# A change to a kernel

A Trainium2 kernel in Tile for eight cores. Each change is traced through the code before it is run; then its result is given, and at the end why.

## The inputs

From the reference program:

~~~python
kernel_name = 'mk_prb_d1_jaxref_r8_79b53e'
~~~

The reference program's inputs, by name, type and shape, before any split over the cores:

~~~text
L0_attn_x: bfloat16 [8, 256, 128]
L0_attn_norm_g: bfloat16 [128]
L0_attn_norm_b: bfloat16 [128]
L0_attn_Wq: bfloat16 [128, 1024]
L0_attn_Wkv: bfloat16 [128, 2048]
L0_attn_q_scale: bfloat16 [64]
L0_attn_k_scale: bfloat16 [64]
L0_attn_null_kv: bfloat16 [16, 4, 64]
L0_attn_Wout: bfloat16 [1024, 128]
L0_ffn_sg_w: bfloat16 [256, 128]
L0_ffn_su_w: bfloat16 [256, 128]
L0_ffn_sd_w: bfloat16 [128, 256]
L0_ffn_router_w: bfloat16 [8, 128]
L0_ffn_routing_bias: bfloat16 [8]
L0_ffn_wg: bfloat16 [8, 256, 128]
L0_ffn_wu: bfloat16 [8, 256, 128]
L0_ffn_wd: bfloat16 [8, 128, 256]
~~~

## The kernel

This version passes the check below. Lines that stand in the diff are not repeated here, as marked.

~~~python
import math
import concourse.tile as tile
from concourse import bass, mybir
from concourse.kernels.custom_comms.mesh import tile_mesh_allgather_device
F32 = mybir.dt.float32
BF16 = mybir.dt.bfloat16
U16 = mybir.dt.uint16
ALU = mybir.AluOpType
ACT = mybir.ActivationFunctionType
AX = mybir.AxisListType
H, DH = 16, 64
EPS = 1e-5
def input_shard_spec():
    return {"L0_attn_x": (("core_a", "core_b", "hbm"), None, None)}
# ... lines 15 to 20 stand in the diff
    out = outs[0]
    x = ins["L0_attn_x"]
    sl = _slopes()
    dram_w = nc.dram_tensor("w_rows", [16, 128], BF16)
    with (
# ... lines 26 to 115 stand in the diff
        mv = wp.tile([128, 2, 2], F32, name="mv")
        for t in range(2):
            nc.vector.bn_stats(st[:, t, :], x_sb[:, t, :])
        for t in range(2):
            nc.vector.bn_aggr(mv[:, t, :], st[:, t, :])
        vv = wp.tile([128, 2, 2], F32, name="vv")
        nc.vector.tensor_scalar(vv[:, 0, :], mv[:, :, 1], 1.0 + EPS, EPS * EPS, op0=ALU.mult, op1=ALU.add)
        nc.vector.tensor_scalar(vv[:, 1, :], mv[:, :, 1], EPS, None, op0=ALU.add)
# ... lines 124 to 270 stand in the diff
                        nc.tensor.matmul(po[:, h - h0, :], pr[:, h, c : c + 128], va[:, v, h, :], start=False,
                                         stop=(v, c) == blocks[-1], skip_group_check=True)
                rl = rp.tile([128, 16], F32, name="rl")
# ... lines 274 to 385 stand in the diff
        for r in range(8):
            eng = nc.sync if r % 2 == 0 else nc.scalar
            eng.dma_start(out=out[r].rearrange("(t p) d -> p t d", p=128),
                          in_=every[:, r, :].rearrange("p (t d) -> p t d", t=2))
~~~

## The check

Each version is built for the chip and then run in the instruction-level simulator with its race detector on. The run must end, and the outputs must be finite and agree with the reference within bounds. A version can fail by a data race, a semaphore race, a deadlock, NaN or inf, wrong values, a read of memory that it has not written, or a refusal by the build. The simulator fills memory that was never written with NaN and refuses most reads of bytes that still belong to an earlier tile. Tile gives a tile its slot at its first write; tiles of one tag take their slots in the order in which the code first writes them, while other ready work may be reordered; a deadlock over slots is found when the kernel is built. The race detector takes semaphore waits and drains, with what follows from them, as order. Queue order serves between TensorE's matmuls and transposes, except in the row-tile case below; on another engine it does not order a compute instruction's write after an earlier compute instruction's read, whatever the distance. It also counts as data races, when nothing orders them, two engines on one PSUM bank and 32-partition quadrant, reads included; two matmuls from different row tiles of one tiling mode into one bank and quadrant; and two Pool instructions in which different Q7 cores both read or both write the same 16 partitions, the cores being counted from each operand's start partition. A wait on an engine's compute instruction covers its earlier compute instructions. Most reads of SBUF or PSUM bytes last written under another tensor's name are refused, padding included.

## Change 1, to the kernel above

~~~diff
--- before.py
+++ after.py
@@ -15,6 +15,8 @@
 def _slopes():
     start = 2.0 ** (-(2.0 ** (-(math.log2(H) - 3))))
     return [start * start**i for i in range(H)]
+ET = mybir.EngineType
+ORDERED = {ET.PE, ET.Activation, ET.DVE, ET.Pool, ET.SP}
 CEN = (64.0, 165.0)
 def kernel(tc, ins, outs):
     nc = tc.nc
@@ -26,90 +28,78 @@
         tc.sbuf_pool(name="const", bufs=1) as cp,
         tc.sbuf_pool(name="work", bufs=1) as wp,
         tc.sbuf_pool(name="rot", bufs=3) as rp,
-        tc.psum_pool(name="pss", bufs=4) as pss,
-        tc.psum_pool(name="psv", bufs=2) as psv,
-        tc.psum_pool(name="psm", bufs=2) as psm,
+        tc.psum_pool(name="ps", bufs=8) as ps,
         nc.allow_low_precision("bf16 operands for the tensor engine"),
+        tc.manual_schedule(engines=ORDERED),
     ):
-        def S(shape=(128, 512), dt=F32):
-            return pss.tile(list(shape), dt, name="s", tag="s")
-        def V(shape=(128, 512), dt=F32):
-            return psv.tile(list(shape), dt, name="v", tag="v")
-        def M(shape=(128, 512), dt=F32):
-            return psm.tile(list(shape), dt, name="m", tag="m")
+        def P(shape=(128, 512), dt=F32):
+            return ps.tile(list(shape), dt, name="p", tag="p")
         x_sb = wp.tile([128, 2, 128], BF16, name="x_sb")
         nc.sync.dma_start(out=x_sb[:], in_=x[0].rearrange("(t p) d -> p t d", p=128))
         nc.scalar.preload_act_table_set("natural_log_exp_and_others")
-        wq = wp.tile([128, 1024], BF16, name="wq")
-        nc.scalar.dma_start(out=wq[:], in_=ins["L0_attn_Wq"][:, :])
-        wk = wp.tile([128, 1024], BF16, name="wk")
-        nc.sync.dma_start(out=wk[:], in_=ins["L0_attn_Wkv"][:, 0:1024])
+        rw = wp.tile([8, 128], BF16, name="rw")
+        nc.scalar.dma_start(out=rw[:], in_=ins["L0_ffn_router_w"][:, :])
         gb = wp.tile([128, 2], BF16, name="gb")
         nc.scalar.dma_start(out=gb[:, 0:1], in_=ins["L0_attn_norm_g"][:].unsqueeze(1))
         nc.scalar.dma_start(out=gb[:, 1:2], in_=ins["L0_attn_norm_b"][:].unsqueeze(1))
+        wq = wp.tile([128, 1024], BF16, name="wq")
+        wk = wp.tile([128, 1024], BF16, name="wk")
         wv = wp.tile([128, 1024], BF16, name="wv")
+        nc.sync.dma_start(out=wq[:], in_=ins["L0_attn_Wq"][:, :])
+        nc.sync.dma_start(out=wk[:], in_=ins["L0_attn_Wkv"][:, 0:1024])
         nc.sync.dma_start(out=wv[:], in_=ins["L0_attn_Wkv"][:, 1024:2048])
-        qks = wp.tile([32, 2, 64], BF16, name="qks")
-        nc.gpsimd.dma_start(out=qks[:, 0, :], in_=ins["L0_attn_q_scale"][:].partition_broadcast(32))
-        nc.gpsimd.dma_start(out=qks[:, 1, :], in_=ins["L0_attn_k_scale"][:].partition_broadcast(32))
+        rb = wp.tile([128, 8], BF16, name="rb")
+        nc.scalar.dma_start(out=rb[:], in_=ins["L0_ffn_routing_bias"][:].partition_broadcast(128))
+        qks = wp.tile([64, 2, 64], BF16, name="qks")
+        nc.sync.dma_start(out=qks[:, 0, :], in_=ins["L0_attn_q_scale"][:].partition_broadcast(64))
+        nc.sync.dma_start(out=qks[:, 1, :], in_=ins["L0_attn_k_scale"][:].partition_broadcast(64))
         nul = wp.tile([32, 128], BF16, name="nul")
-        nc.gpsimd.dma_start(
+        nc.sync.dma_start(
             out=nul[:], in_=ins["L0_attn_null_kv"][:, :, :].rearrange("h (n c) d -> (h n) (c d)", n=2)
         )
-        rw = wp.tile([8, 128], BF16, name="rw")
-        nc.gpsimd.dma_start(out=rw[:], in_=ins["L0_ffn_router_w"][:, :])
-        rb = wp.tile([128, 8], BF16, name="rb")
-        nc.gpsimd.dma_start(out=rb[:], in_=ins["L0_ffn_routing_bias"][:].partition_broadcast(128))
         wgT = wp.tile([128, 1, 2304], BF16, name="wgT")
         wuT = wp.tile([128, 1, 2304], BF16, name="wuT")
         wdT = wp.tile([128, 2, 1152], BF16, name="wdT")
+        wo = wp.tile([128, 8, 128], BF16, name="wo")
         for dst, wname, sname in ((wgT, "L0_ffn_wg", "L0_ffn_sg_w"), (wuT, "L0_ffn_wu", "L0_ffn_su_w")):
             nc.sync.dma_start_transpose(dst[:, :, 0:256], ins[sname][:, :])
             nc.sync.dma_start_transpose(dst[:, :, 256:2304], ins[wname].rearrange("e i h -> (e i) h"))
-        nc.sync.dma_start_transpose(wdT[:, :, 0:128], ins["L0_ffn_sd_w"][:, :])
-        nc.sync.dma_start_transpose(wdT[:, :, 128:1152], ins["L0_ffn_wd"].rearrange("e h i -> (e h) i"))
-        wo = wp.tile([128, 8, 128], BF16, name="wo")
-        nc.sync.dma_start(out=wo[:], in_=ins["L0_attn_Wout"].rearrange("(j p) d -> p j d", p=128))
         zz = cp.tile([128, 512], BF16, name="zz")
         nc.vector.memset(zz[:], 0.0)
-        pz = V()
-        for _ in range(9):
+        idb = cp.tile([128, 128], BF16, name="idb")
+        nc.gpsimd.affine_select(
+            out=idb[:], in_=zz[:, 0:128], compare_op=ALU.not_equal, fill=1.0, base=0,
+            pattern=[[-1, 128]], channel_multiplier=1,
+        )
+        pz = P()
+        for _ in range(8):
             nc.tensor.matmul(pz[:], zz[:, 0:128], zz[:], start=True, stop=True)
-        idb = cp.tile([128, 128], BF16, name="idb")
-        idf = cp.tile([128, 128], F32, name="idf")
-        for t in (idb, idf):
-            nc.gpsimd.memset(t[:], 0.0)
-            nc.gpsimd.affine_select(
-                out=t[:], in_=t[:], compare_op=ALU.not_equal, fill=1.0, base=0,
-                pattern=[[-1, 128]], channel_multiplier=1,
-            )
+        one = cp.tile([128, 128], BF16, name="one")
+        nc.vector.memset(one[:], 1.0)
         ones = cp.tile([128, 4, 32], BF16, name="ones")
         nc.vector.memset(ones[:], 0.0)
         for jj in range(4):
             for a in range(2):
                 nc.vector.memset(ones[a * 64 : (a + 1) * 64, jj, 2 * jj + a : 2 * jj + a + 1], 1.0)
-        sel = cp.tile([64, 8, 64], BF16, name="sel")
-        nc.gpsimd.memset(sel[:], 0.0)
-        for b in (0, 32):
-            nc.gpsimd.affine_select(
-                out=sel[b : b + 32], in_=sel[b : b + 32], compare_op=ALU.not_equal, fill=2.0**8.5, base=0,
-                pattern=[[-1, 8], [0, 64]], channel_multiplier=1,
-            )
-        nc.gpsimd.tensor_tensor(qks[:, 0, :], qks[:, 0, :], qks[:, 1, :], op=ALU.mult)
-        nc.gpsimd.tensor_scalar(qks[:, 0, :], qks[:, 0, :], 8.0, None, op0=ALU.mult)
-        nc.gpsimd.tensor_tensor(sel[0:32], sel[0:32], qks[:, 0:1, :].to_broadcast([32, 8, 64]), op=ALU.mult)
         slo = cp.tile([128, 16], F32, name="slo")
         for h in range(H):
-            nc.gpsimd.memset(slo[:, h : h + 1], sl[h])
-        pos = cp.tile([128, 3], F32, name="pos")
-        nc.gpsimd.iota(pos[:], pattern=[[0, 3]], base=0, channel_multiplier=1,
-                       allow_small_or_imprecise_dtypes=True)
+            nc.vector.memset(slo[:, h : h + 1], sl[h])
+        pos = cp.tile([128, 4], F32, name="pos")
+        for v, off in enumerate((-CEN[0], -CEN[1], 128.0 - CEN[1])):
+            nc.gpsimd.iota(pos[:, v : v + 1], pattern=[[0, 1]], base=int(off), channel_multiplier=1,
+                           allow_small_or_imprecise_dtypes=True)
+        nc.vector.memset(pos[:, 3:4], CEN[0] - CEN[1])
+        prow = cp.tile([128, 1], F32, name="prow")
+        for b in range(4):
+            nc.gpsimd.iota(prow[32 * b : 32 * (b + 1)], pattern=[[0, 1]], base=0, channel_multiplier=1,
+                           allow_small_or_imprecise_dtypes=True)
+        io = cp.tile([128, 8], F32, name="io")
+        nc.gpsimd.iota(io[:], pattern=[[1, 8]], base=0, channel_multiplier=0, allow_small_or_imprecise_dtypes=True)
         arg = cp.tile([128, 4, 16], F32, name="arg")
-        for v, off in enumerate((-CEN[0], -CEN[1], 128.0 - CEN[1])):
-            nc.gpsimd.tensor_scalar(arg[:, v, :], slo[:], pos[:, v : v + 1], None, op0=ALU.mult)
-            nc.vector.scalar_tensor_tensor(out=arg[:, v, :], in0=slo[:], scalar=off, in1=arg[:, v, :],
-                                           op0=ALU.mult, op1=ALU.add)
-        nc.gpsimd.tensor_scalar(arg[:, 3, :], slo[:], CEN[0] - CEN[1], None, op0=ALU.mult)
+        nc.vector.tensor_tensor(arg[:], pos[:].unsqueeze(2).to_broadcast([128, 4, 16]),
+                                slo[:].unsqueeze(1).to_broadcast([128, 4, 16]), op=ALU.mult)
+        ind = cp.tile([128, 8], BF16, name="ind")
+        nc.vector.tensor_scalar(ind[:], io[:], prow[:], 2.0**8.5, op0=ALU.is_equal, op1=ALU.mult)
         av = cp.tile([128, 4, 16], BF16, name="av")
         nc.scalar.activation(av[:], arg[:], ACT.Exp)
         st = wp.tile([128, 2, 6], F32, name="st")
@@ -124,147 +114,218 @@
         nc.scalar.activation(vv[:], vv[:], ACT.Ln)
         rs = wp.tile([128, 2, 2], F32, name="rs")
         nc.scalar.activation(rs[:], vv[:], ACT.Exp, scale=-0.5)
+        pxr = P((128, 2, 256), BF16)
+        nc.tensor.transpose(pxr[:, 1, 0:8], rw[:], idb[0:8, 0:8])
+        for t in range(2):
+            nc.tensor.transpose(pxr[:, 0, t * 128 : (t + 1) * 128], x_sb[:, t, :], idb[:])
+        xr = wp.tile([128, 2, 256], BF16, name="xr")
+        nc.scalar.copy(xr[:, 0, :], pxr[:, 0, :])
+        nc.scalar.copy(xr[:, 1, 0:8], pxr[:, 1, 0:8])
+        gbf = wp.tile([128, 2], F32, name="gbf")
+        nc.scalar.copy(gbf[:], gb[:])
+        pl = P((128, 3, 8))
+        nc.tensor.matmul(pl[:, 2, :], one[:], xr[:, 1, 0:8], start=True, stop=True)
+        for t in range(2):
+            nc.tensor.matmul(pl[:, t, :], xr[:, 0, t * 128 : (t + 1) * 128], xr[:, 1, 0:8], start=False, stop=True,
+                             skip_group_check=True)
         xqn = wp.tile([128, 2, 2, 128], BF16, name="xqn")
-        for t in range(2):
-            nc.vector.tensor_scalar(xqn[:, 0, t, :], x_sb[:, t, :], mv[:, t, 0:1], rs[:, 0, t : t + 1],
-                                    op0=ALU.subtract, op1=ALU.mult)
-        for t in range(2):
-            nc.vector.tensor_scalar(xqn[:, 1, t, :], x_sb[:, t, :], mv[:, t, 0:1], rs[:, 1, t : t + 1],
-                                    op0=ALU.subtract, op1=ALU.mult)
-        gbf = wp.tile([128, 2], F32, name="gbf")
-        nc.vector.tensor_copy(gbf[:], gb[:])
+        for c in range(2):
+            for t in range(2):
+                nc.vector.tensor_scalar(xqn[:, c, t, :], x_sb[:, t, :], mv[:, t, 0:1], rs[:, c, t : t + 1],
+                                        op0=ALU.subtract, op1=ALU.mult)
         xqT = wp.tile([128, 256], BF16, name="xqT")
         xnT = wp.tile([128, 256], BF16, name="xnT")
-        pt = M((128, 2, 256), BF16)
+        pt = P((128, 2, 256), BF16)
         for c in range(2):
             for t in range(2):
                 nc.tensor.transpose(pt[:, c, t * 128 : (t + 1) * 128], xqn[:, c, t, :], idb[:])
         nc.vector.tensor_scalar(xqT[:], pt[:, 0, :], gbf[:, 0:1], gbf[:, 1:2], op0=ALU.mult, op1=ALU.add)
         nc.scalar.copy(xnT[:], pt[:, 1, :])
-        xn = wp.tile([128, 2, 128], F32, name="xn")
-        for t in range(2):
-            nc.gpsimd.tensor_scalar(xn[:, t, :], x_sb[:, t, :], mv[:, t, 0:1], rs[:, 1, t : t + 1],
-                                    op0=ALU.subtract, op1=ALU.mult)
+        rsum = wp.tile([128, 8], F32, name="rsum")
+        nl = wp.tile([128, 2, 8], F32, name="nl")
+        nc.vector.tensor_copy(rsum[:], pl[:, 2, :])
+        for t in range(2):
+            nc.vector.scalar_tensor_tensor(out=nl[:, t, :], in0=rsum[:], scalar=mv[:, t, 0:1], in1=pl[:, t, :],
+                                           op0=ALU.mult, op1=ALU.subtract)
+        for t in range(2):
+            nc.vector.scalar_tensor_tensor(out=nl[:, t, :], in0=nl[:, t, :], scalar=rs[:, 1, t : t + 1], in1=rb[:],
+                                           op0=ALU.mult, op1=ALU.subtract)
+        prob = wp.tile([128, 2, 8], F32, name="prob")
+        mx = wp.tile([128, 2, 8], F32, name="mx")
+        mi = wp.tile([128, 2, 8], U16, name="mi")
+        mf = wp.tile([128, 2, 2], F32, name="mf")
+        sm = wp.tile([128, 2], F32, name="sm")
+        tp = wp.tile([128, 2, 2], F32, name="tp")
+        wr = wp.tile([128, 2, 2, 8], F32, name="wr")
+        wt = wp.tile([128, 2, 8], BF16, name="wt")
+        wrow = wp.tile([16, 128], BF16, name="wrow")
+        wb = wp.tile([128, 2, 8, 128], BF16, name="wb")
+        def router_a():
+            nc.scalar.activation(nl[:], nl[:], ACT.Exp)
+        def router_b():
+            nc.vector.tensor_scalar(nl[:], nl[:], 1.0, None, op0=ALU.add)
+            nc.vector.reciprocal(prob[:], nl[:])
+            for t in range(2):
+                nc.vector.max_with_indices(mx[:, t, :], mi[:, t, :], prob[:, t, :])
+        def router_c():
+            nc.gpsimd.tensor_copy(mf[:], mi[:, :, 0:2])
+            nc.gpsimd.tensor_tensor(sm[:], mx[:, :, 0], mx[:, :, 1], op=ALU.add)
+            nc.vector.reciprocal(sm[:], sm[:])
+            nc.vector.tensor_tensor(tp[:], mx[:, :, 0:2], sm[:].unsqueeze(2).to_broadcast([128, 2, 2]), op=ALU.mult)
+        def router_d():
+            for t in range(2):
+                for k in range(2):
+                    nc.vector.tensor_scalar(wr[:, t, k, :], io[:], mf[:, t, k : k + 1], tp[:, t, k : k + 1],
+                                            op0=ALU.is_equal, op1=ALU.mult)
+            nc.gpsimd.tensor_tensor(wt[:], wr[:, :, 0, :], wr[:, :, 1, :], op=ALU.add)
+        def router_e():
+            pw = P((16, 128), BF16)
+            nc.tensor.transpose(pw[:], wt[:].rearrange("p t e -> p (t e)"), idb[:])
+            nc.vector.tensor_copy(wrow[:], pw[:])
+            nc.sync.dma_start(out=dram_w[:, :], in_=wrow[:])
+            nc.sync.dma_start(out=wb[:].rearrange("p t e n -> p (t e n)"),
+                              in_=dram_w[:, :].rearrange("a b -> (a b)").partition_broadcast(128))
+            nc.sync.dma_start_transpose(wdT[:, :, 0:128], ins["L0_ffn_sd_w"][:, :])
+            nc.sync.dma_start_transpose(wdT[:, :, 128:1152], ins["L0_ffn_wd"].rearrange("e h i -> (e h) i"))
+            nc.sync.dma_start(out=wo[:], in_=ins["L0_attn_Wout"].rearrange("(j p) d -> p j d", p=128))
+        xw = wp.tile([128, 8, 256], BF16, name="xw")
+        def weigh(e0, e1, eng):
+            eng.tensor_tensor(
+                xw[:, e0:e1, :].rearrange("p e (t n) -> p e t n", t=2),
+                wb[:, :, e0:e1, :].rearrange("p t e n -> p e t n"),
+                xnT[:].rearrange("p (t n) -> p t n", t=2).unsqueeze(1).to_broadcast([128, e1 - e0, 2, 128]),
+                op=ALU.mult,
+            )
+        sel = cp.tile([128, 8, 64], BF16, name="sel")
         raw = {n: wp.tile([128, 8, 256], BF16, name=n + "raw") for n in "qk"}
         hat = {n: wp.tile([128, 8, 256], BF16, name=n + "hat") for n in "qk"}
         sqs = {n: wp.tile([128, 8, 256], BF16, name=n + "sq") for n in "qk"}
         qh, kh = hat["q"], hat["k"]
-        def project(half):
-            for g in (2 * half, 2 * half + 1):
-                s = slice(2 * g, 2 * g + 2)
-                for n, w, src in (("q", wq, xqT), ("k", wk, xnT)):
-                    p = S((128, 2, 256)) if half == 0 else M((128, 2, 256))
-                    for j in (2 * g, 2 * g + 1):
-                        nc.tensor.matmul(p[:, j % 2, :], w[:, j * 128 : (j + 1) * 128], src[:], start=True, stop=True)
-                    nc.scalar.copy(raw[n][:, s, :], p[:])
-                    eng = nc.gpsimd if (n == "k" and g % 2 == 0) else nc.vector
-                    eng.tensor_tensor(sqs[n][:, s, :], raw[n][:, s, :], raw[n][:, s, :], op=ALU.mult)
+        def project(g):
+            out_p = []
+            for w, src in ((wq, xqT), (wk, xnT)):
+                p = P((128, 2, 256))
+                for j in (2 * g, 2 * g + 1):
+                    nc.tensor.matmul(p[:, j % 2, :], w[:, j * 128 : (j + 1) * 128], src[:], start=True, stop=True)
+                out_p.append(p)
+            return out_p
+        def evac(g, n, p):
+            nc.scalar.copy(raw[n][:, 2 * g : 2 * g + 2, :], p[:])
+        def square(g, n, eng):
+            s = slice(2 * g, 2 * g + 2)
+            eng.tensor_tensor(sqs[n][:, s, :], raw[n][:, s, :], raw[n][:, s, :], op=ALU.mult)
         rr = {}
         def norms(half):
-            n2 = M((64, 256))
+            n2 = P((128, 128))
             for jj in range(4):
-                for b, n in ((0, "q"), (32, "k")):
-                    nc.tensor.matmul(n2[b : b + 32, :], ones[:, jj, :], sqs[n][:, 4 * half + jj, :],
-                                     start=(jj == 0), stop=(jj == 3), skip_group_check=True)
-            c = wp.tile([64, 256], F32, name=f"n2_{half}")
+                for n in range(2):
+                    for th in range(2):
+                        b = 32 * (2 * n + th)
+                        nc.tensor.matmul(n2[b : b + 32, :], ones[:, jj, :],
+                                         sqs["qk"[n]][:, 4 * half + jj, th * 128 : (th + 1) * 128],
+                                         start=(jj == 0), stop=(jj == 3), skip_group_check=True,
+                                         tile_position=(0, b))
+            return n2
+        def norm_clamp(half, n2):
+            c = wp.tile([128, 128], F32, name=f"n2_{half}")
             nc.vector.tensor_scalar(c[:], n2[:], 1e-24, 2.0**17, op0=ALU.max, op1=ALU.mult)
+            return c
+        def norm_root(half, c):
             nc.scalar.activation(c[:], c[:], ACT.Ln)
-            r = wp.tile([64, 256], BF16, name=f"r_{half}")
+            r = wp.tile([128, 128], BF16, name=f"r_{half}")
             nc.scalar.activation(r[:], c[:], ACT.Exp, scale=-0.5)
             rr[half] = r
-        def scale(half):
-            for g in (2 * half, 2 * half + 1):
-                s = slice(2 * g, 2 * g + 2)
-                for b, n in ((0, "q"), (32, "k")):
-                    p = M((128, 2, 256))
-                    for j in (2 * g, 2 * g + 1):
-                        jj = j - 4 * half
-                        nc.tensor.matmul(p[:, j % 2, :],
+        def scale(g):
+            half = g // 2
+            s = slice(2 * g, 2 * g + 2)
+            for n in range(2):
+                p = P((128, 2, 256))
+                for j in (2 * g, 2 * g + 1):
+                    jj = j - 4 * half
+                    for th in range(2):
+                        b = 32 * (2 * n + th)
+                        nc.tensor.matmul(p[:, j % 2, th * 128 : (th + 1) * 128],
                                          sel[b : b + 32, 2 * jj : 2 * jj + 2, :].rearrange("p a d -> p (a d)"),
-                                         rr[half][b : b + 32, :], start=True, stop=True)
-                    nc.vector.tensor_tensor(hat[n][:, s, :], raw[n][:, s, :], p[:], op=ALU.mult)
+                                         rr[half][b : b + 32, :], start=True, stop=True, skip_group_check=True,
+                                         tile_position=(b, 0))
+                nc.vector.tensor_tensor(hat["qk"[n]][:, s, :], raw["qk"[n]][:, s, :], p[:], op=ALU.mult)
         pr = wp.tile([128, 16, 384], BF16, name="pr")
         def scores(j):
+            pp = [P(), P()]
+            for c, k0, q0 in ((0, 0, 0), (256, 128, 128)):
+                for a in range(2):
+                    r = slice(a * 64, (a + 1) * 64)
+                    nc.tensor.matmul(pp[a][:, c : c + 256 - q0], kh[r, j, k0 : k0 + 128], qh[r, j, q0:256],
+                                     start=True, stop=True)
             for a in range(2):
-                h = 2 * j + a
-                p = S()
-                r = slice(a * 64, (a + 1) * 64)
-                nc.tensor.matmul(p[:, 0:256], kh[r, j, 0:128], qh[r, j, :], start=True, stop=True)
-                nc.tensor.matmul(p[:, 256:384], kh[r, j, 128:256], qh[r, j, 128:256], start=True, stop=True)
-                nc.scalar.activation(pr[:, h, :], p[:, 0:384], ACT.Exp)
+                nc.scalar.activation(pr[:, 2 * j + a, :], pp[a][:, 0:384], ACT.Exp)
             s = slice(2 * j, 2 * j + 2)
             for c in (0, 256):
                 nc.gpsimd.affine_select(out=pr[:, s, c : c + 128], in_=pr[:, s, c : c + 128], compare_op=ALU.is_ge,
                                         fill=0.0, base=0, pattern=[[0, 2], [1, 128]], channel_multiplier=-1)
         va = wp.tile([128, 3, 16, 65], BF16, name="va")
-        def values():
-            for kt in range(2):
-                v = 2 * kt
-                for c in range(2):
-                    p = V((128, 8, 64))
-                    nc.tensor.matmul(p[:], xnT[:, kt * 128 : (kt + 1) * 128], wv[:, c * 512 : (c + 1) * 512],
-                                     start=True, stop=True)
-                    s = slice(c * 8, (c + 1) * 8)
-                    nc.vector.tensor_tensor(va[:, v, s, 0:64], p[:], av[:, v, s].unsqueeze(2).to_broadcast([128, 8, 64]),
-                                            op=ALU.mult)
-                nc.gpsimd.tensor_copy(va[:, v, :, 64:65], av[:, v, :].unsqueeze(2))
-            nc.gpsimd.tensor_tensor(va[:, 1], va[:, 0], av[:, 3, :].unsqueeze(2).to_broadcast([128, 16, 65]),
-                                    op=ALU.mult)
-        project(0)
-        norms(0)
-        values()
-        project(1)
-        scale(0)
-        norms(1)
+        def value_mm(kt, c):
+            p = P((128, 8, 64))
+            nc.tensor.matmul(p[:], xnT[:, kt * 128 : (kt + 1) * 128], wv[:, c * 512 : (c + 1) * 512],
+                             start=True, stop=True)
+            return p
+        def value_ev(kt, c, p):
+            s = slice(c * 8, (c + 1) * 8)
+            nc.vector.tensor_tensor(va[:, 2 * kt, s, 0:64], p[:],
+                                    av[:, 2 * kt, s].unsqueeze(2).to_broadcast([128, 8, 64]), op=ALU.mult)
         ns = wp.tile([32, 64], F32, name="ns")
         nn = wp.tile([32, 2], F32, name="nn")
-        nc.gpsimd.tensor_tensor(ns[:], nul[:, 0:64], nul[:, 0:64], op=ALU.mult)
-        nc.vector.reduce_sum(nn[:, 0:1], ns[:], axis=AX.X)
-        nc.vector.tensor_scalar(nn[:, 0:1], nn[:, 0:1], 1e-24, 2.0**17, op0=ALU.max, op1=ALU.mult)
-        nc.scalar.activation(nn[:, 0:1], nn[:, 0:1], ACT.Ln)
-        nc.scalar.activation(nn[:, 1:2], nn[:, 0:1], ACT.Exp, scale=-0.5)
         nk = wp.tile([32, 2, 64], BF16, name="nk")
-        for a in range(2):
-            nc.vector.tensor_scalar(nk[:, a, :], nul[:, 0:64], nn[:, 1:2], 2.0**8.5, op0=ALU.mult, op1=ALU.mult)
-        pnk = M((128, 32), BF16)
-        nc.tensor.transpose(pnk[:], nk[:].rearrange("p a d -> p (a d)"), idb[0:32, 0:32])
         nkm = cp.tile([128, 8, 32], BF16, name="nkm")
-        nc.gpsimd.memset(nkm[:], 1.0)
-        for a in range(2):
-            q = nkm[a * 64 : (a + 1) * 64]
-            for base, s0 in ((-2 * a, 1), (2 * a + 1, -1)):
-                nc.gpsimd.affine_select(out=q, in_=q, compare_op=ALU.is_ge, fill=0.0, base=base,
-                                        pattern=[[-4 * s0, 8], [s0, 32]], channel_multiplier=0)
         nkb = wp.tile([128, 8, 32], BF16, name="nkb")
-        nc.vector.tensor_tensor(nkb[:], nkm[:], pnk[:].unsqueeze(1).to_broadcast([128, 8, 32]), op=ALU.mult)
         pm = wp.tile([32, 2, 16], F32, name="pm")
-        pi = wp.tile([32, 16], F32, name="pi")
-        nc.gpsimd.iota(pi[:], pattern=[[-2, 16]], base=-2, channel_multiplier=1, allow_small_or_imprecise_dtypes=True)
-        for qt in range(2):
-            nc.vector.scalar_tensor_tensor(out=pm[:, qt, :], in0=pi[:], scalar=-CEN[qt], in1=slo[0:32, :],
-                                           op0=ALU.add, op1=ALU.mult)
-        nc.vector.tensor_scalar(pm[:], pm[:], 0.0, None, op0=ALU.min)
-        nc.scalar.activation(pm[:], pm[:], ACT.Exp)
-        for base, cm, step in ((0, 1, -2), (1, -1, 2)):
-            nc.gpsimd.affine_select(out=pm[:], in_=pm[:], compare_op=ALU.is_ge, fill=0.0, base=base,
-                                    pattern=[[0, 2], [step, 16]], channel_multiplier=cm)
+        pi = wp.tile([32, 2, 16], F32, name="pi")
         nva = wp.tile([32, 2, 16, 65], BF16, name="nva")
-        for qt in range(2):
-            nc.gpsimd.tensor_tensor(nva[:, qt, :, 0:64], nul[:, 64:128].unsqueeze(1).to_broadcast([32, 16, 64]),
-                                    pm[:, qt, :].unsqueeze(2).to_broadcast([32, 16, 64]), op=ALU.mult)
-        nc.gpsimd.tensor_copy(nva[:, :, :, 64:65], pm[:].unsqueeze(3))
-        pn = wp.tile([32, 3, 256], BF16, name="pn")
-        def nulls(g, pairs):
-            p = M((32, 256))
-            for j in pairs:
-                nc.tensor.matmul(p[:], nkb[:, j, :], qh[:, j, :], start=(j == pairs[0]), stop=(j == pairs[-1]))
-            nc.scalar.activation(pn[:, g, :], p[:], ACT.Exp)
+        pn = wp.tile([32, 2, 256], BF16, name="pn")
+        def null_masks():
+            nc.gpsimd.memset(nkm[:], 1.0)
+            for a in range(2):
+                q = nkm[a * 64 : (a + 1) * 64]
+                for base, s0 in ((-2 * a, 1), (2 * a + 1, -1)):
+                    nc.gpsimd.affine_select(out=q, in_=q, compare_op=ALU.is_ge, fill=0.0, base=base,
+                                            pattern=[[-4 * s0, 8], [s0, 32]], channel_multiplier=0)
+            for qt in range(2):
+                nc.gpsimd.iota(pi[:, qt, :], pattern=[[-2, 16]], base=-2 - int(CEN[qt]), channel_multiplier=1,
+                               allow_small_or_imprecise_dtypes=True)
+            nc.vector.tensor_tensor(pm[:], pi[:], slo[0:32, :].unsqueeze(1).to_broadcast([32, 2, 16]), op=ALU.mult)
+            nc.vector.tensor_scalar(pm[:], pm[:], 0.0, None, op0=ALU.min)
+            nc.scalar.activation(pm[:], pm[:], ACT.Exp)
+        def null_keys():
+            nc.gpsimd.tensor_tensor(ns[:], nul[:, 0:64], nul[:, 0:64], op=ALU.mult)
+            nc.vector.reduce_sum(nn[:, 0:1], ns[:], axis=AX.X)
+            nc.vector.tensor_scalar(nn[:, 0:1], nn[:, 0:1], 1e-24, 2.0**17, op0=ALU.max, op1=ALU.mult)
+            nc.scalar.activation(nn[:, 0:1], nn[:, 0:1], ACT.Ln)
+            nc.scalar.activation(nn[:, 1:2], nn[:, 0:1], ACT.Exp, scale=-0.5)
+            for a in range(2):
+                nc.vector.tensor_scalar(nk[:, a, :], nul[:, 0:64], nn[:, 1:2], 2.0**8.5, op0=ALU.mult, op1=ALU.mult)
+            pnk = P((128, 32), BF16)
+            nc.tensor.transpose(pnk[:], nk[:].rearrange("p a d -> p (a d)"), idb[0:32, 0:32])
+            nc.vector.tensor_tensor(nkb[:], nkm[:], pnk[:].unsqueeze(1).to_broadcast([128, 8, 32]), op=ALU.mult)
+        def null_values():
+            for base, cm, step in ((0, 1, -2), (1, -1, 2)):
+                nc.gpsimd.affine_select(out=pm[:], in_=pm[:], compare_op=ALU.is_ge, fill=0.0, base=base,
+                                        pattern=[[0, 2], [step, 16]], channel_multiplier=cm)
+            nc.vector.tensor_tensor(nva[:, :, :, 0:64],
+                                    nul[:, 64:128].unsqueeze(1).unsqueeze(1).to_broadcast([32, 2, 16, 64]),
+                                    pm[:].unsqueeze(3).to_broadcast([32, 2, 16, 64]), op=ALU.mult)
+            nc.gpsimd.tensor_copy(nva[:, :, :, 64:65], pm[:].unsqueeze(3))
+        def nulls(half):
+            p = P((32, 256))
+            for j in range(4 * half, 4 * half + 4):
+                nc.tensor.matmul(p[:], nkb[:, j, :], qh[:, j, :], start=(j % 4 == 0), stop=(j % 4 == 3))
+            nc.scalar.activation(pn[:, half, :], p[:], ACT.Exp)
         ob = wp.tile([128, 2, 16, 64], BF16, name="ob")
-        def attend(g, h0, n):
+        def attend(g):
+            h0, n = 4 * g, 4
             for qt in range(2):
-                po = V((128, n, 65))
+                po = P((128, n, 65))
                 blocks = [(0, 0)] if qt == 0 else [(1, 128), (2, 256)]
-                nc.tensor.matmul(po[:], pn[:, g, qt * 128 : (qt + 1) * 128], nva[:, qt, h0 : h0 + n, :],
+                nc.tensor.matmul(po[:], pn[:, g // 2, qt * 128 : (qt + 1) * 128], nva[:, qt, h0 : h0 + n, :],
                                  start=True, stop=False, skip_group_check=True)
                 for h in range(h0, h0 + n):
                     for v, c in blocks:
@@ -274,112 +335,127 @@
                 nc.vector.reciprocal(rl[:, 0:n], po[:, :, 64])
                 nc.vector.tensor_tensor(ob[:, qt, h0 : h0 + n, :], po[:, :, 0:64],
                                         rl[:, 0:n].unsqueeze(2).to_broadcast([128, n, 64]), op=ALU.mult)
-        scores(0)
-        scores(1)
-        ptf = M((128, 256), F32)
-        for t in range(2):
-            nc.tensor.transpose(ptf[:, t * 128 : (t + 1) * 128], xn[:, t, :], idf[:])
-        xnTf = wp.tile([128, 256], F32, name="xnTf")
-        nc.scalar.copy(xnTf[:], ptf[:])
-        prw = M((128, 8), BF16)
-        nc.tensor.transpose(prw[:], rw[:], idb[0:8, 0:8])
-        rwT = wp.tile([128, 8], F32, name="rwT")
-        nc.vector.tensor_copy(rwT[:], prw[:])
-        pl = M((128, 2, 8))
-        for t in range(2):
-            nc.tensor.matmul(pl[:, t, :], xnTf[:, t * 128 : (t + 1) * 128], rwT[:], start=True, stop=True)
-        lg = wp.tile([128, 2, 8], F32, name="lg")
-        nc.vector.tensor_tensor(lg[:], pl[:], rb[:].unsqueeze(1).to_broadcast([128, 2, 8]), op=ALU.add)
-        nc.scalar.activation(lg[:], lg[:], ACT.Exp, scale=-1.0)
-        nc.vector.tensor_scalar(lg[:], lg[:], 1.0, None, op0=ALU.add)
-        prob = wp.tile([128, 2, 8], F32, name="prob")
-        nc.vector.reciprocal(prob[:], lg[:])
-        mx = wp.tile([128, 2, 8], F32, name="mx")
-        mi = wp.tile([128, 2, 8], U16, name="mi")
-        for t in range(2):
-            nc.vector.max_with_indices(mx[:, t, :], mi[:, t, :], prob[:, t, :])
-        mf = wp.tile([128, 2, 2], F32, name="mf")
-        nc.gpsimd.tensor_copy(mf[:], mi[:, :, 0:2])
-        sm = wp.tile([128, 2], F32, name="sm")
-        nc.gpsimd.tensor_tensor(sm[:], mx[:, :, 0], mx[:, :, 1], op=ALU.add)
-        nc.vector.reciprocal(sm[:], sm[:])
-        io = cp.tile([128, 8], F32, name="io")
-        nc.gpsimd.iota(io[:], pattern=[[1, 8]], base=0, channel_multiplier=0, allow_small_or_imprecise_dtypes=True)
-        tp = wp.tile([128, 2, 2], F32, name="tp")
-        nc.gpsimd.tensor_tensor(tp[:], mx[:, :, 0:2], sm[:].unsqueeze(2).to_broadcast([128, 2, 2]), op=ALU.mult)
-        wr = wp.tile([128, 2, 2, 8], F32, name="wr")
-        wt = wp.tile([128, 2, 8], BF16, name="wt")
-        for t in range(2):
-            for k in range(2):
-                nc.gpsimd.tensor_scalar(wr[:, t, k, :], io[:], mf[:, t, k : k + 1], tp[:, t, k : k + 1],
-                                        op0=ALU.is_equal, op1=ALU.mult)
-        nc.gpsimd.tensor_tensor(wt[:], wr[:, :, 0, :], wr[:, :, 1, :], op=ALU.add)
-        pw = M((16, 128), BF16)
-        nc.tensor.transpose(pw[:], wt[:].rearrange("p t e -> p (t e)"), idb[:])
-        wrow = wp.tile([16, 128], BF16, name="wrow")
-        nc.vector.tensor_copy(wrow[:], pw[:])
-        nc.sync.dma_start(out=dram_w[:, :], in_=wrow[:])
-        wb = wp.tile([128, 2, 8, 128], BF16, name="wb")
-        nc.sync.dma_start(out=wb[:].rearrange("p t e n -> p (t e n)"),
-                          in_=dram_w[:, :].rearrange("a b -> (a b)").partition_broadcast(128))
-        xw = wp.tile([128, 8, 256], BF16, name="xw")
-        for t in range(2):
-            s = slice(t * 128, (t + 1) * 128)
-            nc.gpsimd.tensor_tensor(xw[:, :, s], wb[:, t], xnT[:, s].unsqueeze(1).to_broadcast([128, 8, 128]),
-                                    op=ALU.mult)
-        scale(1)
-        nulls(0, [0, 1, 2])
-        scores(2)
-        scores(3)
-        attend(0, 0, 6)
-        scores(4)
-        nulls(1, [3, 4, 5])
-        scores(5)
-        attend(1, 6, 6)
-        nulls(2, [6, 7])
-        scores(6)
-        scores(7)
-        attend(2, 12, 4)
         hh = wp.tile([128, 9, 2, 256], BF16, name="hh")
+        pf = {}
         def expert(e):
-            pg = S((128, 2, 256))
-            pu = M((128, 2, 256))
+            pg = P((128, 2, 256))
+            pu = P((128, 2, 256))
             for i in range(2):
                 c = slice(e * 256 + i * 128, e * 256 + (i + 1) * 128)
                 nc.tensor.matmul(pg[:, i, :], wgT[:, 0, c], xnT[:], start=True, stop=True)
+            for i in range(2):
+                c = slice(e * 256 + i * 128, e * 256 + (i + 1) * 128)
                 nc.tensor.matmul(pu[:, i, :], wuT[:, 0, c], xnT[:] if e == 0 else xw[:, e - 1, :],
                                  start=True, stop=True)
             sg = rp.tile([128, 2, 256], BF16, name="sg")
             nc.scalar.activation(sg[:], pg[:], ACT.Silu)
             nc.vector.tensor_tensor(hh[:, e], pu[:], sg[:], op=ALU.mult)
+        def down(e):
+            if e == 0:
+                pf[0] = P((128, 2, 128))
+            for t in range(2):
+                for i in range(2):
+                    nc.tensor.matmul(pf[0][:, t, :], hh[:, e, i, t * 128 : (t + 1) * 128],
+                                     wdT[:, i, e * 128 : (e + 1) * 128], start=(e == 0 and t == 0 and i == 0),
+                                     stop=(e == 8 and i == 1), skip_group_check=True)
         xa = wp.tile([128, 2, 128], F32, name="xa")
         def attn_out(qt):
-            pt = S((128, 8, 128), BF16)
+            pt = P((128, 8, 128), BF16)
             for j in range(8):
                 nc.tensor.transpose(pt[:, j, :], ob[:, qt, 2 * j : 2 * j + 2, :].rearrange("p h d -> p (h d)"), idb[:])
             ot = rp.tile([128, 8, 128], BF16, name="ot")
             nc.scalar.copy(ot[:], pt[:])
-            pa = S((128, 128))
+            pa = P((128, 128))
             for j in range(8):
                 nc.tensor.matmul(pa[:], ot[:, j, :], wo[:, j, :], start=(j == 0), stop=(j == 7))
             nc.vector.tensor_tensor(xa[:, qt, :], pa[:], x_sb[:, qt, :], op=ALU.add)
+        p0 = project(0)
+        router_a()
+        evac(0, "q", p0[0])
+        evac(0, "k", p0[1])
+        router_b()
+        square(0, "q", nc.vector)
+        square(0, "k", nc.vector)
+        router_c()
+        p1 = project(1)
+        evac(1, "q", p1[0])
+        evac(1, "k", p1[1])
+        router_d()
+        nc.gpsimd.tensor_tensor(qks[:, 0, :], qks[:, 0, :], qks[:, 1, :], op=ALU.mult)
+        kk = cp.tile([128, 64], BF16, name="kk")
+        nc.gpsimd.memset(kk[64:128], 1.0)
+        nc.gpsimd.tensor_scalar(kk[0:64], qks[:, 0, :], 8.0, None, op0=ALU.mult)
+        nc.gpsimd.tensor_tensor(sel[:], kk[:].unsqueeze(1).to_broadcast([128, 8, 64]),
+                                ind[:].unsqueeze(2).to_broadcast([128, 8, 64]), op=ALU.mult)
+        square(1, "q", nc.vector)
+        square(1, "k", nc.vector)
+        v00 = value_mm(0, 0)
+        v01 = value_mm(0, 1)
+        n20 = norms(0)
+        p2 = project(2)
+        evac(2, "q", p2[0])
+        c0 = norm_clamp(0, n20)
+        norm_root(0, c0)
+        router_e()
+        value_ev(0, 0, v00)
+        value_ev(0, 1, v01)
+        null_masks()
+        evac(2, "k", p2[1])
+        scale(0)
+        p3 = project(3)
+        evac(3, "q", p3[0])
+        evac(3, "k", p3[1])
+        scores(0)
+        square(2, "q", nc.vector)
+        square(2, "k", nc.gpsimd)
+        scale(1)
+        scores(1)
+        square(3, "q", nc.vector)
+        square(3, "k", nc.gpsimd)
+        nc.gpsimd.tensor_copy(va[:, 0, :, 64:65], av[:, 0, :].unsqueeze(2))
+        nc.gpsimd.tensor_tensor(va[:, 1], va[:, 0], av[:, 3, :].unsqueeze(2).to_broadcast([128, 16, 65]),
+                                op=ALU.mult)
+        nc.gpsimd.tensor_copy(va[:, 2, :, 64:65], av[:, 2, :].unsqueeze(2))
+        null_keys()
+        null_values()
+        v10 = value_mm(1, 0)
+        v11 = value_mm(1, 1)
+        value_ev(1, 0, v10)
+        value_ev(1, 1, v11)
+        scores(2)
+        n21 = norms(1)
+        c1 = norm_clamp(1, n21)
+        norm_root(1, c1)
+        nulls(0)
+        scores(3)
+        scale(2)
+        attend(0)
+        scores(4)
+        weigh(0, 2, nc.gpsimd)
+        attend(1)
+        scale(3)
+        scores(5)
+        weigh(2, 4, nc.gpsimd)
+        nulls(1)
+        scores(6)
+        weigh(4, 6, nc.vector)
+        attend(2)
+        scores(7)
+        weigh(6, 8, nc.vector)
         expert(0)
+        attend(3)
         expert(1)
+        down(0)
+        expert(2)
         attn_out(0)
-        expert(2)
+        down(1)
         attn_out(1)
         for e in range(3, 9):
             expert(e)
+            down(e - 1)
+        down(8)
         mine = wp.tile([128, 2, 128], BF16, name="mine")
-        pf = [V((128, 128)) for _ in range(2)]
-        for e in range(9):
-            for t in range(2):
-                for i in range(2):
-                    nc.tensor.matmul(pf[t][:], hh[:, e, i, t * 128 : (t + 1) * 128],
-                                     wdT[:, i, e * 128 : (e + 1) * 128],
-                                     start=(e == 0 and i == 0), stop=(e == 8 and i == 1))
-        for t in range(2):
-            nc.vector.tensor_tensor(mine[:, t, :], pf[t][:], xa[:, t, :], op=ALU.add)
+        nc.vector.tensor_tensor(mine[:], pf[0][:], xa[:], op=ALU.add)
         every = wp.tile([128, 8, 256], BF16, name="every")
         tile_mesh_allgather_device(tc, every[:], mine[:].rearrange("p t d -> p (t d)"), "R p f -> S p R f",
                                    replica_groups=[list(range(8))])
~~~

### Trace

1. The diff, in order.
   - Header: `ORDERED`, and `tc.manual_schedule(engines=ORDERED)`.
   - Pools: three PSUM pools (4+2+2) become one pool `ps`, tag `p`, 8 slots.
   - Loads: reordered. `qks` grows to 64 partitions. `wdT` and `wo` loads move into `router_e`.
   - Constants: `idb` comes from `zz`; new `one`, `prow`, `io`, `ind`; `pos` has 4 columns; `arg` is one product.
   - Router: logits from raw `x` (`pxr`, `xr`, `pl`, `rsum`, `nl`).
   - `sel` becomes [128, 8, 64], built from `kk` and `ind`.
   - `norms`: four 32-partition blocks, with `tile_position=(0, b)`.
   - `scale`: two token halves per bank, with `tile_position=(b, 0)`.
   - `scores`: two banks, one per head. `nulls`, `attend`: 4 heads per group.
   - `pf`: one bank across nine experts. The tail is a hand-written order.

2. PSUM slots. Do the tiles of tag `p` block each other? First writes are `pz`, `pxr`, `pl`, `pt`, `p0` (2), `p1` (2): 8 slots. `v00` then takes `pz`'s slot, `v01` that of `pxr`, `n20` that of `pl`, and `p2` those of `pt` and `p0[0]`. `pw` takes `p0[1]`'s. `scale(0)` takes the two of `p1`, evacuated on ScalarE earlier. `p3` takes those of `v00` and `v01`, read by `value_ev`, which VectorE meets before `scale(0)`'s products. In the tail `pf[0]` holds one slot while `pg` and `pu` rotate through the other seven. Each release precedes its need in these orders, so no cycle appears.

3. Router values. `pl[:, 2, :]` has `start=True`, then `pl[:, t, :]` has `start=False`. Does the second kind add to stale data? By the Trainium skill's PSUM page, the first clears the bits of the whole bank on the written quadrants, and all 128 partitions are written. The two later column ranges find clear bits and overwrite. `nl` is mean·sum(w) − x·w, then times `rs` minus `rb`, which is the negated logit; Exp, plus 1 and reciprocal give the sigmoid. The algebra holds.

4. Constants. `pos` columns are p−64, p−165, p−37 and −101; times `slo` this equals the removed sums. `prow` is p mod 32. `ind[p, m]` is 2^8.5 where m equals p mod 32, and zero for rows 8 to 31 of each block. `sel[p, m, d]` is `kk[p, d]*ind[p, m]`: q rows 0–63 carry the scales times 8, k rows 64–127 carry 1. All 128 rows of `kk` are written before `sel` reads them.

5. Pool neighbours. `nc.gpsimd.iota(prow[32 * b : 32 * (b + 1)]...` at b=1 writes partitions 32–47 with core 0, counted from the operand's start. The `pos` iotas just before write partitions 32–47 of another tensor with core 2, and the printed lines give no dependency between them. `kk[64:128]` after `wt` has the same form. The check's wording could cover these writes even though the bytes differ. Whether the builder adds a wait is not printed, so this remains a possible race.

6. `norms`. For jj=0 the matmuls write `n2[0:32]`, `[32:64]`, `[64:96]` and `[96:128]`, with K=128 from `ones` and positions (0,0), (0,32), (0,64), (0,96). Do they conflict in the one bank? These are column tiles of one row tile and touch different quadrants. Zero regions are per quadrant, so each `start=(jj == 0)` clears only its own. This closes.

7. `scores`. `kh[r, ...]` with a=0 sits in rows 0–63 and a=1 in rows 64–127, so the two heads use different row tiles. The outputs go to `pp[0]` and `pp[1]`, two live tiles and hence two banks. Both matmuls into one `pp[a]` share a row tile, so no bank is shared across row tiles here.

8. `scale`. The lines are `b = 32 * (2 * n + th)`, output `p[:, j % 2, th * 128 : (th + 1) * 128]`, and `tile_position=(b, 0)`. First call, g=0, n=0: `p = P((128, 2, 256))` is 512 fp32 values, 2 KiB, one bank. By hand:
   - j=0, th=0: b=0, `sel[0:32]`, `rr[0][0:32]`, row tile 0, columns 0–127 of the bank, partitions 0–127.
   - j=0, th=1: b=32, row tile 32, columns 128–255, same bank, all four quadrants.
   - j=1, th=0: row tile 0, columns 256–383.
   - j=1, th=1: row tile 32, columns 384–511.
   For n=1 the pair is row tiles 64 and 96, again in one bank. The last call, g=3, repeats this with jj=2 and 3.

9. Does anything order th=0 against th=1? Each has K=32 and M=128, one tiling mode. All read `sel` and `rr[half]`, written earlier by other engines, and they write disjoint columns; nothing makes one matmul wait on its neighbour. Both are on TensorE, and between matmuls of one tiling mode into one bank and quadrant the check accepts queue order there only within a row tile. The Trainium skill's PSUM page says that different row tiles may not access one bank at the same time and that software must keep them apart; disjoint columns do not help. The removed code fixed b per tile `p` (0 for q, 32 for k), so each bank saw one row tile. The new `th` loop breaks that.

10. Is a wait implied by Tile? Same-bank pairs of two different engines are serialised, but two TensorE instructions get queue order only, and different row tiles into one bank are the named exception. `skip_group_check=True` concerns accumulation groups and adds no wait. The suspicion stands, on every call of `scale`.

11. Remaining places. `attend` opens each bank with one start and then adds onto it; `va[:, v, h, :]` is written before its first read. In `down` only the first matmul has `start`, and the t=1 columns find clear bits. `nulls(0)` needs `nkb` from `null_keys`, and `qh` pairs 0–3 from `scale(0)` and `scale(1)`, both earlier. `weigh` reads `wb`, loaded in `router_e`. None of these fails first.

12. Weighing. The possible Pool overlap in step 5 is in the same class but uncertain. The row-tile collision in `scale` follows from the printed positions on any schedule, and no build refusal or deadlock was found ahead of it. The forecast is a data race: row tiles 0 and 32 writing one PSUM bank and quadrant in `scale(0)`.

Verdict before the run: it fails with a data race (chance of passing: 6 in 100).

### Result

The version failed with a data race.

~~~text
concourse.bass_interp.WorkerRaceCondition: Worker process crashed during simulation: 1 (exit code 1), 2 (exit code 1), 3 (exit code 1), 4 (exit code 1), 5 (exit code 1), 6 (exit code 1), 7 (exit code 1), 8 (exit code 1)
Worker 1 raised bass_rust.PsumBankConflict: PSUM bank conflict (core 0): PE WRITE(p_372) and the earlier PE WRITE(p_372) both use PSUM bank 3, partitions 0-31, and nothing orders them: the earlier instruction is PE instruction #100 and engine PE is only synchronized with PE instructions through #92. PSUM collision: two Tensor Engine matmuls from different row tiles (stationary operands at SBUF partitions 0 and 32, tiling mode 32x128) write the same PSUM bank quadrant (partitions 0-127 and 0-127) without ordering. The PE array runs different row tiles of one tiling mode concurrently; on trn2 th [cut]
Prior Instruction I-373 :  PE Matmult wait:S[Activation_88]>=15 out=[dt.float32@p_372_set:[[512, 128], [1, 128]]] in=[dt.bfloat16@r_0_349_set:[[128, 32], [1, 128]], dt.bfloat16@sel_256_set:[[512, 32], [1, 128]]] start_tensor_calc=True stop_tensor_calc=True tile_size=(32, 128) tile_position=(0, 0) ldweights=False  layer=timed_kernel
Current Instruction I-374 :  PE Matmult out=[dt.float32@p_372_set+128:[[512, 128], [1, 128]]] in=[dt.bfloat16@r_0_349_set+4096:[[128, 32], [1, 128]], dt.bfloat16@sel_256_set+16384:[[512, 32], [1, 128]]] start_tensor_calc=True stop_tensor_calc=True tile_size=(32, 128) tile_position=(32, 0) ldweights=False  layer=timed_kernel
Prior Instruction Traceback:
File "kernel.py", line 404, in kernel
scale(0)
File "kernel.py", line 247, in scale
nc.tensor.matmul(p[:, j % 2, th * 128 : (th + 1) * 128],
~~~

## Trying a fix

Steps 8 and 9 found this fault: PE instruction #100 and its successor, I-373 and I-374 in `scale(0)`, use row tiles 0 and 32 and write columns 0 and 128 onward of p_372 in bank 3, unordered. Each row tile needs its own PSUM tile.

~~~diff
--- before.py
+++ after.py
@@ -240,14 +240,15 @@
             s = slice(2 * g, 2 * g + 2)
             for n in range(2):
-                p = P((128, 2, 256))
-                for j in (2 * g, 2 * g + 1):
-                    jj = j - 4 * half
-                    for th in range(2):
-                        b = 32 * (2 * n + th)
-                        nc.tensor.matmul(p[:, j % 2, th * 128 : (th + 1) * 128],
+                for th in range(2):
+                    p = P((128, 2, 128))
+                    b = 32 * (2 * n + th)
+                    q = slice(th * 128, (th + 1) * 128)
+                    for j in (2 * g, 2 * g + 1):
+                        jj = j - 4 * half
+                        nc.tensor.matmul(p[:, j % 2, :],
                                          sel[b : b + 32, 2 * jj : 2 * jj + 2, :].rearrange("p a d -> p (a d)"),
                                          rr[half][b : b + 32, :], start=True, stop=True, skip_group_check=True,
                                          tile_position=(b, 0))
-                nc.vector.tensor_tensor(hat["qk"[n]][:, s, :], raw["qk"[n]][:, s, :], p[:], op=ALU.mult)
+                    nc.vector.tensor_tensor(hat["qk"[n]][:, s, q], raw["qk"[n]][:, s, q], p[:], op=ALU.mult)
         pr = wp.tile([128, 16, 384], BF16, name="pr")
         def scores(j):
~~~

Each tile `p` now has one value of b, so one row tile per bank, and a later tile in that bank waits for the VectorE product. Every call takes four tiles instead of two, but each product follows its matmuls in program order, so the eight slots should not form a cycle. The two products fill both token halves of `hat`. `scores` already separates its row tiles. What remains is a fault in the later, never simulated part. Chance of passing: 80 in 100.

The patched version passed the check.

The pass confirms the cause and the deadlock forecast: with one `b` per tile `p`, no race was left, and the later part ran clean as well. It was not run on a chip. The patch cures the fault. It keeps the token split and the four row tiles, and gives up the single VectorE product per `n`: each call now makes four products on four PSUM tiles. No other printed loop puts two row tiles of one tiling mode into one PSUM tile.

## Why change 1 failed

The deciding rule is on the Trainium skill's PSUM page: matmuls from different row tiles may not access one bank at the same time, and software must keep them apart. Before the change `b` was fixed for each tile `p`, 0 for q and 32 for k, and two live tiles never share a bank. A chip is harmed too: that page reports error 1004 at four or more fp32 columns per matmul, and here there are 128.

The trace in hindsight. The forecast was right, and steps 8 to 10 decided it. Step 1 is false at "`nulls`, `attend`: 4 heads per group": each call of `nulls` takes four pairs, which is eight heads, and only `attend` takes four. It is also false where it lists `io` as new: the removed router code already built `io`, and the change only moves it up. Step 2 hands out named slots in turn, which no printed line shows; the message gives a bank for the first tile of `scale(0)` and names no slot. Its freedom from deadlock over slots is borne out, since both the failing and the patched version were built and simulated.

Step 5 left open whether the `prow` iotas and the `kk` memset race on Pool. The patched version keeps both unchanged and passed, so the check finds no race there; the pass does not show what orders them. The later places in step 11 were not reached in the failing version; in the patched version they ran and passed.

To carry over. When a change lets a matmul's operand start partition vary inside the loop that fills one PSUM tile, list the row tile of every matmul into that bank; disjoint columns and TensorE queue order do not separate different row tiles of one tiling mode that write the same bank and quadrant. They need separate PSUM tiles, or a wait or an explicit drain between them.
